# A change to a kernel

A Trainium2 kernel in raw Bass. Each change is traced through the code before it is run; then its result is given, and at the end why.

## The inputs

The reference program's inputs, by name, type and shape:

~~~text
x: float32 [8, 256, 512]
ctx_2048: float32 [8, 256, 512]
L0_attn_Wq: float32 [512, 2048]
L0_attn_Wk: float32 [512, 512]
L0_attn_Wv: float32 [512, 512]
L0_attn_Wo: float32 [2048, 512]
L0_attn_bo: float32 [512]
L0_xattn_ssm_kernel: float32 [32, 512]
L0_xattn_D: float32 [32]
L0_ffn_w_gate_up: float32 [4096, 512]
L0_ffn_w_proj: float32 [512, 2048]
~~~

## The kernel

This version passes the check below. Parts that the changes do not touch are left out, as marked.

~~~python
import itertools
from contextlib import ExitStack
import concourse.bass as bass
import numpy as np
from concourse import mybir
F32 = mybir.dt.float32
F16 = mybir.dt.float16
BF16 = mybir.dt.bfloat16
I32 = mybir.dt.int32
U16 = mybir.dt.uint16
ALU = mybir.AluOpType
ACT = mybir.ActivationFunctionType
# ... lines 13 to 16 left out
B, S, D = 8, 256, 512
TT = S // P
DB = D // P
NH, NG, DH = 32, 8, 64
# ... lines 21 to 23 left out
K_UNITS = KV // (2 * P)
UNITS = K_UNITS + NG
LATE = 3
EARLY = UNITS - LATE
KEY_UNITS = {0: 0, 5: 1}
QUERY_UNITS = {n: g for g, n in enumerate(n for n in range(UNITS) if n not in KEY_UNITS)}
# ... lines 30 to 66 left out
def decoder_layer(nc, x, ctx_pairs, wq, wk, wv, wo, bo, kern, dcoef, w_gu, w_p, rope_cos, rope_sin, key_bias, query_bias,
                  ident, out):
    x2_d = nc.dram_tensor("x2_scratch", (B * S, D), F32).ap()
    halves_d = nc.dram_tensor("unit_halves", (UNITS, 4, HALF, REP, S), F16).ap()
# ... lines 71 to 82 left out
    with ExitStack() as stack:
# ... lines 84 to 88 left out
        bank = stack.enter_context(nc.psum_tensor("bank", [P, 8, 512], F32))
# ... lines 90 to 158 left out
                sb3 = sb_in(p3)
                outT16 = outT[:].bitcast(U16)
                stage = hbuf[:, TT:, :].rearrange("p a d -> p (a d)").rearrange("p (l s) -> p l s", l=LB)
                hid = sb3("hid", [P, 2, HB, S])
                hn_hi = sb3("hn_hi", [P, HB, S], F16)
                silu = sb3("silu", [P, 2, 2 * S])
                odd_halves = sb3("odd_halves", [P, 2 * DB, S], F16)
                token_halves = sb3("token_halves", [P, TT, 2, D], F16)
                sqsum = sb3("sqsum", [P, 2, 2 * S])
                sumT = sb3("sumT", [P, S])
                mean = sb3("mean", [P, S // SQ])
                rms = sb3("rms", [P, S // SQ])
                rmsT = sb3("rmsT", [P, S])
                ones = sb3("ones", [P, P])
                square = toep[:, 0:2, :]
                pairs = cpair[:].rearrange("p a c n -> p (a c n)").bitcast(F16)
                even_hi, even_lo = [pairs[:, v * DB * S:(v + 1) * DB * S].rearrange("p (k s) -> p k s", k=DB) for v in range(2)]
                even_halves = pairs[:, 0:2 * DB * S].rearrange("p (k s) -> p k s", k=2 * DB)
                h3_halves = (even_halves, odd_halves)
                h3_hi, h3_lo = (even_hi, odd_halves[:, 0:DB]), (even_lo, odd_halves[:, DB:])
                tail_hi, tail_lo = [guT[:, k, :].bitcast(F16).rearrange("p (c s) -> p c s", c=HB) for k in range(2)]
                hn_lo = kv[:].rearrange("p a c n -> p (a c n)").bitcast(F16)[:, 0:HB * S].rearrange("p (c s) -> p c s", c=HB)
        hT_hi, hT_lo = hT_halves[:, 0:DB], hT_halves[:, DB:]
        row_halves = parts[:, RING - 1].rearrange("p a h s -> p (a h s)").bitcast(F16).rearrange("p (i v d) -> p i v d", i=TT, v=2)
        wq_raw = region_o[:].rearrange("p (c k n) -> p c k n", c=Q_PIECES, k=DB)
        wo_parts = region_o[:].bitcast(F16).rearrange("p (c v r n) -> p c v r n", v=2, c=O_PIECES, n=D)
        wo_hi = [wo_parts[:, c, 0] for c in range(O_PIECES)]
        wo_lo = [wo_parts[:, c, 1] for c in range(O_PIECES)]
        wo_slots = region_o[:].rearrange("p (c r n) -> p c r n", c=O_PIECES, n=D)
        wo_raw = ([wo_slots[:, c + O_SHIFT] for c in range(O_PIECES - O_SHIFT)]
                  + [wffn[:, 2 * c + 2:2 * c + 4, :] for c in range(O_SHIFT)])
        wk_raw = region_c[:, 0:DB * KV].rearrange("p (k n) -> p k n", k=DB)
        wv_raw = region_c[:, DB * KV:2 * DB * KV].rearrange("p (k n) -> p k n", k=DB)
        scores_end = 3 * REP * CAUSAL
        sc = region_c[:, 0:scores_end].rearrange("p (n c) -> p n c", n=3)
        rsumT = region_c[:, scores_end + S:]
        sc_first = sc[:, :, 0:REP * S].rearrange("p n (h s) -> p n h s", h=REP)
        sc_second = sc[:, :, REP * S:].rearrange("p n (h s) -> p n h s", h=REP)
        bias_rows = slice(2 * HALF, 2 * HALF + BIAS_ROWS)
        biased = slice(0, 2 * HALF + BIAS_ROWS)
        key_bias_s = xres[:, 0, 0:S // 2].bitcast(F16)
        kpad = ctx_lo[0:HM, CB // 2:].rearrange("p c s -> p (c s)").bitcast(F32)[:, 0:P + D]
        early_squares = ctx_hi[:, CB // 2:].rearrange("p c s -> p (c s)").bitcast(F32).rearrange("p (n c) -> p n c", c=P)
        wo_square, wo_ones = wffn[:, 0, 0:P], wffn[:, 0, P:2 * P]
        wffn_parts = wffn[:].rearrange("p t n -> p (t n)").bitcast(BF16).rearrange("p (v t n) -> p v t n", v=2, t=WQT)
        w_by, w_ternary = wffn_parts[:, 0], wffn_parts[:, 1]
        CUT_SLOT, LAST_IN_CUT = 2, 5
        HALVES = (slice(0, WQT // 2), slice(WQT // 2, WQT))
        cut_from = CUT_SLOT * REP * CAUSAL
        w_cut = region_c[:, cut_from:cut_from + WQT * 512 // 2].bitcast(BF16).rearrange("p (t n) -> p t n", t=WQT)
        def value_half(t, g, v):
            return v_s[:, t, g * DH + v * SQ:g * DH + (v + 1) * SQ]
        I_K, I_V, I_O = 0, 3, 6
        I_Q = (1, 2, 4, 5)
        TOP_AT = ((7, 0), (6, 0), (7, 2), (7, 3), (7, 0), (7, 1), (1, 0))
        q_cols = [slice(c * (NH * DH // Q_PIECES), (c + 1) * (NH * DH // Q_PIECES)) for c in range(Q_PIECES)]
        o_rows = [slice(c * (CB // O_PIECES), (c + 1) * (CB // O_PIECES)) for c in range(O_PIECES)]
        first_keys, later_keys = slice(0, KV // K_UNITS), slice(KV // K_UNITS, KV)
        k_first, k_later = slice(NH * DH, NH * DH + KV // K_UNITS), slice(NH * DH + KV // K_UNITS, NH * DH + KV)
        v_cols = slice(NH * DH + KV, NH * DH + 2 * KV)
        WEIGHTS = {
            I_K: (wk_raw[:, :, first_keys], w_hi[:, :, k_first], w_lo[:, :, k_first]),
            I_V: (wv_raw, w_hi[:, :, v_cols], w_lo[:, :, v_cols]),
            **{n: (wq_raw[:, c], w_hi[:, :, cols], w_lo[:, :, cols]) for c, (n, cols) in enumerate(zip(I_Q, q_cols))},
        }
        BY_ROWS = range(I_K + 1, I_O)
        WO_BY_MAX, WO_BY_ROWS = (0, 1, 3), (6, 7, 2, 4, 5)
        def square_and_ones(n):
            return (early_squares[:, n], early_squares[:, SCALES]) if n != I_O else (wo_square, wo_ones)
        key_bias_in = sem("key_bias_in")
        bo_in = sem("bo_in")
        ident_in = sem("ident_in")
        rope_in = sem("rope_in")
        kern_in = sem("kern_in")
        w_in = [sem(f"w_in{n}") for n in range(2 + Q_PIECES)]
        wo_in = [sem(f"wo_in{n}") for n in range(O_PIECES)]
        xin_in = sem("xin_in")
        xres_in = sem("xres_in")
        wffn_in = sem("wffn_in")
        wpiece_done = sem("wpiece_done")
        wo_row_summed = sem("wo_row_summed")
        wmax_done = sem("wmax_done")
        squared = sem("squared")
        row_summed = sem("row_summed")
        row_squared = sem("row_squared")
        top_filled = sem("top_filled")
        wscale_step = sem("wscale_step")
        w_hi_done = sem("w_hi_done")
        w_lo_done = sem("w_lo_done")
        later_keys_hi_done = sem("later_keys_hi_done")
        later_keys_lo_done = sem("later_keys_lo_done")
        wo_hi_done = sem("wo_hi_done")
        wo_lo_done = sem("wo_lo_done")
        undo_done = sem("undo_done")
        kpad_step = sem("kpad_step")
        kpad_stored = sem("kpad_stored")
        fills = sem("fills")
        ln_step = sem("ln_step")
        var_done = sem("var_done")
        rstd_done = sem("rstd_done")
        ln_done = sem("ln_done")
        t_filled = sem("t_filled")
        hT_hi_done = sem("hT_hi_done")
        hT_lo_done = sem("hT_lo_done")
        hT_in = sem("hT_in")
        v_filled = sem("v_filled")
        unit_filled = sem("unit_filled")
        unit_turned = sem("unit_turned")
# ... lines 267 to 270 left out
        unit_in = [sem(f"unit_in{n}") for n in range(UNITS)]
# ... lines 272 to 293 left out
        quant_step = sem("quant_step")
        spread_done = sem("spread_done")
        quant_stored = sem("quant_stored")
        x2r_in = [sem(f"x2r_in{n}") for n in range(2)]
        tern_in = sem("tern_in")
        qT_free = sem("qT_free")
        qT_last_free = sem("qT_last_free")
        h2_done = sem("h2_done")
        t2_filled = sem("t2_filled")
        qT_done = sem("qT_done")
        toep_in = [sem(f"toep_in{p}") for p in range(AHEAD)]
        kv_ready = sem("kv_ready")
        y_filled = sem("y_filled")
        y_first_filled = sem("y_first_filled")
        y_free = sem("y_free")
        halved = sem("halved")
        mix_done = sem("mix_done")
        ones_done = sem("ones_done")
        first_staged = sem("first_staged")
        first_mixed = sem("first_mixed")
        staged = sem("staged")
        to_filled = sem("to_filled")
        planes_done = sem("planes_done")
        planes_in = sem("planes_in")
        rows_done = sem("rows_done")
        x3_done = sem("x3_done")
        h3_done = sem("h3_done")
        t3_filled = sem("t3_filled")
        h3_hi_done = sem("h3_hi_done")
        h3_lo_done = sem("h3_lo_done")
        h3_in = sem("h3_in")
        up_filled = sem("up_filled")
        silu_done = sem("silu_done")
        hid_done = sem("hid_done")
        square_done = sem("square_done")
        sqsum_done = sem("sqsum_done")
        sqsum_joined = sem("sqsum_joined")
        sum_filled = sem("sum_filled")
        sum_turned = sem("sum_turned")
        rms_turned = sem("rms_turned")
        mean_done = sem("mean_done")
        rms_done = sem("rms_done")
        hn_done = sem("hn_done")
        hn_hi_done = sem("hn_hi_done")
        hn_lo_done = sem("hn_lo_done")
        down_filled = sem("down_filled")
        y_done = sem("y_done")
        out_stored = sem("out_stored")
        N_ROPE = 2
        FIRST_QUANT_STORES, QUANT_STORES = 16 * (1 + FIRST_PT), 16 * (1 + WQT - GUT)
        FIRST_LOADS, LOADS = 16 * (1 + FIRST_PT // PT_OF_BLOCK), 16 * 2
# ... lines 345 to 351 stand in the diff
        FIRST_OUT, FIRST_TURN3, OUT = 0, 2, 6
        TAIL_SUM_AT, TAIL_BOTH = 5, 3 * HB // 4
        PLACED_K, PLACED_Q = 16 * 3, 16 * 2
        QUANT_STEPS = 11
        THRESHOLDS, DIGITS = 4, 8
        TURN = 512
        GU_TURNS = 2 * HID // TURN
        TURNS = GU_TURNS + HID // TURN
        SC_BANKS, PV_BANKS, SUM_BANK, WO_BANKS = (0, 1, 2), (3, 6), 7, (4, 5)
        def unit_bank(n):
            return SC_BANKS[(n + 2) % 3] if n < EARLY else WO_BANKS[(n - EARLY) % 2]
        FIRST_BANKS = (2, 0, 1, 5, 6, 3, 4, 5, 4, 5)
        AHEAD_BANKS = (4, 5, 4)
        def pv_bank(g):
            return PV_BANKS[g % 2]
        STORES = UNITS // 2
        X2_BANKS, X2_EARLY = SC_BANKS, (B - 1) * TT
        X2_LOADS = (range(0, 6), range(6, X2_EARLY))
        X2_BEHIND_OUTPUT = {3: range(0, 3), 5: range(8, 11), 6: range(11, X2_EARLY)}
        X2_BEHIND_VALUES = {6: range(3, 5), 7: range(5, 8)}
        X2_BEHIND_NORMALISE = {4: range(0, 4), 5: range(4, 7), 6: range(7, 9), 7: range(9, X2_EARLY)}
        def x2_bank(n):
            return X2_BANKS[n % 3] if n < X2_EARLY else (PV_BANKS[1], SUM_BANK)[n - X2_EARLY]
        def turned_x2(n):
            heads = slice(n % TT * (HM // TT), (n % TT + 1) * (HM // TT))
            return (bank[:, x2_bank(n), :].rearrange("p (l h r) -> p l h r", l=LB, r=HD), qT[:, :, n // TT, heads, :])
        LAST_X2 = B * TT - 1
        passed = sem("passed")
        def wait_apart(eng, signal, value):
            eng.wait_ge(signal, value)
            eng.sem_inc(passed, 1)
        block = stack.enter_context(nc.Block())
        @block.sync
        def _(sp):
            def load_x(b):
                sp.dma_start(xin[:], x_t[b]).then_inc(xin_in, 16)
            def load_residual(b):
                sp.dma_start(xres[:], x_t[b]).then_inc(xres_in, 16)
            def load_p_block(block, tiles):
                sp.dma_start(wffn[:, tiles, :].rearrange("p a (c d) -> p (a c) d", d=S), p_t[block]).then_inc(wffn_in, 16)
            def load_first_ffn():
                sp.dma_start(wffn[:, 0:WQT - FIRST_PT, :], gu_tiles[:, 0:WQT - FIRST_PT, :]).then_inc(wffn_in, 16)
                for block in range(FIRST_PT // PT_OF_BLOCK):
                    start = WQT - FIRST_PT + PT_OF_BLOCK * block
                    load_p_block(block, slice(start, start + PT_OF_BLOCK))
            def load_ffn(f):
                sp.dma_start(wffn[:, 0:GUT, :], gu_t[f - 1]).then_inc(wffn_in, 16)
                load_p_block(f + 1, slice(GUT, WQT))
            def store_p_tile(block, half, t):
                sp.dma_start(pq_t[block, :, 2 * half:2 * half + 2, :],
                             w_ternary[:, t, :].rearrange("p (c d) -> p c d", d=S)).then_inc(quant_stored, 16)
# ... lines 403 to 436 left out
            def store_unit(b, n):
                sp.wait_ge(unit_lo_done, UNITS * b + n + 1)
# ... lines 439 to 461 left out
            def place_early(b):
                place_units(b, range(EARLY))
# ... lines 464 to 467 left out
            for n in range(2, UNITS):
# ... lines 469 to 473 left out
                for c in WO_BEHIND_UNIT.get(n, ()):
# ... lines 475 to 492 left out
            def late_units(b):
                for n in range(EARLY, UNITS):
# ... lines 495 to 528 left out
            place_units(B - 1, range(EARLY, EARLY + 1))
            next_residual(B - 1, 4 * TT * (B - 1) + 2 * TT)
            for n in range(EARLY + 1, UNITS):
# ... lines 532 to 536 left out
            sp.wait_ge(unit_filled, UNITS * B)
# ... lines 538 to 579 left out
        def _(pe):
# ... lines 581 to 595 left out
            def project(b, n, first=False, to=None, between=None):
                if n == 0 and not first and to is None:
                    pe.wait_ge(hT_in, 16 * TT * (b - 1))
                elif n == 0:
                    pe.wait_ge(hT_lo_done, TT * (b + 1))
                elif to is not None and n == 2:
                    pe.wait_ge(unit_turned, UNITS * b + 1)
                elif first and n in (6, 7):
                    pe.wait_ge(v_ready, n - 5)
                elif first and n >= 8:
                    pe.wait_ge(unit_turned, n - 1)
                elif not first and 3 <= n < EARLY:
                    pe.wait_ge(unit_turned, UNITS * b + n - 2)
                elif not first and n >= EARLY + TT:
                    pe.wait_ge(unit_turned, UNITS * b + n - 1)
                elif not first and n >= EARLY:
                    pe.wait_ge(v_ready, TT * b + n - EARLY + 1)
                col = NH * DH + 2 * P * KEY_UNITS[n] if n in KEY_UNITS else 2 * P * QUERY_UNITS[n]
                if to is None:
                    to = FIRST_BANKS[n] if first else unit_bank(n)
                for t in range(2):
                    if t and between is not None:
                        top(between)
                    mm = feature_tile(bank[:, to, t * S:(t + 1) * S], col + t * P)
                mm.then_inc(unit_filled, 1)
            def project_values(b, i, first):
                if not first:
                    pe.wait_ge(wo_undone, TT * (b - 1) + i + 1)
                elif i == 1:
                    pe.wait_ge(unit_turned, 4)
# ... lines 626 to 630 left out
            def scores(b, g, first=False):
# ... lines 632 to 636 left out
                else:
                    pe.wait_ge(unit_turned, 3 if first else UNITS * b + EARLY)
# ... lines 639 to 656 left out
            def values(b, g, first):
                pe.wait_ge(masked, NG * b + g + 1)
                if g == 0 and first:
                    pe.wait_ge(unit_turned, 6)
# ... lines 661 to 680 left out
            def output(b, g):
                pe.wait_ge(ctx_lo_done, NG * b + g + 1)
                for i in range(TT) if g else reversed(range(TT)):
                    if g == 0:
                        pe.wait_ge(unit_turned, UNITS * (b + 1) - i)
                    cols = slice(i * P, (i + 1) * P)
                    mm = split_product(bank[:, WO_BANKS[i], :],
                                       [((ctx_hi[:, c, cols], ctx_lo[:, c, cols]), (wo_hi[g][:, c - 2 * g, :], wo_lo[g][:, c - 2 * g, :]))
                                        for c in (2 * g, 2 * g + 1)], g == 0, g == NG - 1)
                    if g == NG - 1:
                        mm.then_inc(wo_filled, 1)
            def filler(b, step):
                if step < TT:
                    project_values(b, step, False)
                elif step < TT + LATE:
                    project(b, EARLY + step - TT)
                else:
                    output(b, step - WO_AFTER)
            def attend(b):
# ... lines 700 to 707 left out
                for n in range(EARLY):
                    project(b + 1, n)
                    if n < len(left):
                        output(b, left[n])
# ... lines 712 to 718 left out
            def last_batch():
                b = B - 1
                for step in range(STEPS):
# ... lines 722 to 724 left out
                    for n in X2_BEHIND_OUTPUT.get(step - WO_AFTER, ()):
# ... lines 726 to 730 left out
                    for n in X2_BEHIND_VALUES.get(step - 2, ()):
                        turn_x2(n)
                for g in range(STEPS - WO_AFTER, NG):
                    output(b, g)
                    for n in X2_BEHIND_OUTPUT.get(g, ()):
                        turn_x2(n)
            def top(n):
                where, part = TOP_AT[n]
                square, ones = square_and_ones(n)
                if n in BY_ROWS:
                    pe.wait_ge(row_squared, n)
                    if n > I_Q[0]:
                        pe.wait_ge(wscale_step, SCALE_STEPS * (n - 1) + 1)
                else:
                    pe.wait_ge(squared, 1 if n == I_K else 2)
                if n == I_O:
                    pe.wait_ge(fills, 4)
                pe.matmul(bank[:, where, part * P:(part + 1) * P], ones, square, start=True, stop=True).then_inc(top_filled, 1)
            def first_batch():
                pe.wait_ge(fills, 3)
                top(I_K)
                pe.wait_ge(ident_in, 16)
                for i in range(TT):
                    turn(0, i)
                top(I_Q[0])
                pe.wait_ge(w_lo_done, I_K + 1)
                project(0, 0, True, between=I_Q[1])
                top(I_V)
                pe.wait_ge(w_lo_done, I_Q[0] + 1)
                project(0, 1, True)
                project(0, 2, True)
                pe.wait_ge(w_lo_done, I_Q[1] + 1)
                project(0, 3, True)
                top(I_Q[2])
                project(0, 4, True)
                pe.wait_ge(later_keys_lo_done, 1)
                project(0, 5, True)
                pe.wait_ge(w_lo_done, I_V + 1)
                project_values(0, 0, True)
                scores(0, 0, True)
                top(I_Q[3])
                project_values(0, 1, True)
                scores(0, 1, True)
                pe.wait_ge(w_lo_done, I_Q[2] + 1)
                for n in range(6, 8):
                    project(0, n, True)
                for step in range(2, STEPS):
                    if step == 3:
                        pe.wait_ge(w_lo_done, I_Q[3] + 1)
                    if 3 <= step < 5:
                        project(0, step + 5, True)
                    if 6 <= step < 6 + len(AHEAD_BANKS):
                        project(1, step - 6, to=AHEAD_BANKS[step - 6])
                    if step < NG:
                        scores(0, step, True)
                    if step == 5:
                        pe.wait_ge(unit_turned, UNITS)
                        for i in range(TT):
# ... lines 789 to 804 stand in the diff
            last_batch()
            def convolve_some(n, batches, rows):
                p = n % 2
                for l in rows:
                    dst = bank[:, 4 * p + l, :].rearrange("p (b c) -> p b c", c=HD * HD)[:, batches, 0:NP]
                    for m in range(l + 1):
                        d = l - m
                        mm = pe.matmul(dst, toep[:, n, d * P:(d + 1) * P], kv[:, p, m * B + batches.start:m * B + batches.stop, :],
                                       start=(m == 0), stop=(m == l))
                return mm
            def convolve(h, n):
                pe.wait_ge(kv_ready, h + 1)
                convolve_some(n, slice(0, B), range(LB)).then_inc(y_filled, 1)
            pe.wait_ge(qT_free, X2_EARLY)
            pe.wait_ge(pv_free, NG * B)
            convolve(0, 0)
            pe.wait_ge(kv_ready, 2)
            pe.wait_ge(wo_undone, TT * B)
            convolve_some(1, slice(0, B), (0, 1))
            for n in range(X2_EARLY, B * TT):
                turn_x2(n)
            pe.wait_ge(qT_free, LAST_X2)
            convolve_some(1, slice(0, B), (2,))
            pe.wait_ge(qT_last_free, 1)
            convolve_some(1, slice(0, B), (3,)).then_inc(y_filled, 1)
            for h in range(2, AHEAD):
                pe.wait_ge(y_free, h - 1)
                convolve(h, h)
            with pe.Fori(1, HM // AHEAD - 1) as q:
                for n in range(AHEAD):
                    pe.wait_ge(y_free, AHEAD * q + n - 1)
                    convolve(AHEAD * q + n, n)
            for n in range(AHEAD - 1):
                pe.wait_ge(y_free, HM - AHEAD + n - 1)
                convolve(HM - AHEAD + n, n)
            def turn_out_tile(i, to):
                for k in range(LB):
                    mm = pe.transpose(bank[:, to + i, k * P:(k + 1) * P], stage[:, k, i * P:(i + 1) * P], ident_s[:])
                mm.then_inc(to_filled, 1)
            def turn_out(b):
                pe.wait_ge(staged, b + 1)
                for i in range(TT):
                    turn_out_tile(i, OUT)
            def turn_h3_tile(b, i, to):
                pe.wait_ge(h3_done, TT * b + i + 1)
                for k in range(DB):
                    mm = pe.transpose(bank[:, to + i, k * P:(k + 1) * P], hbuf[:, i, k * P:(k + 1) * P], ident_s[:])
                mm.then_inc(t3_filled, 1)
            def turn_h3(b):
                for i in range(TT):
                    turn_h3_tile(b, i, OUT)
# ... lines 856 to 945 left out
        def _(act):
# ... lines 947 to 966 left out
            def high_wo(c):
                if c == 0:
                    act.wait_ge(wscale_step, SCALE_STEPS * (I_O + 1))
                    act.wait_ge(wo_in[0], 16)
                if c >= O_SHIFT:
                    act.wait_ge(wo_lo_done, c - O_SHIFT + 1)
                act.activation(wo_hi[c], wo_raw[c], ACT.Copy, scale=wscale[:, I_O:I_O + 1]).then_inc(wo_hi_done, 1)
# ... lines 974 to 978 left out
            def high_unit(b, n, first=False):
                act.wait_ge(unit_summed, UNITS * b + n + 1)
# ... lines 981 to 998 left out
            def attend(b):
                for step in range(STEPS):
# ... lines 1001 to 1012 left out
                    if 2 <= step < 2 + LATE:
                        high_unit(b, EARLY + step - 2)
# ... lines 1015 to 1020 left out
                for n in range(EARLY):
# ... lines 1022 to 1029 left out
            def last_batch():
                b = B - 1
                for step in range(STEPS):
# ... lines 1033 to 1038 left out
                    for n in X2_BEHIND_OUTPUT.get(step - WO_AFTER, ()):
# ... lines 1040 to 1042 left out
                    if 2 <= step < 2 + LATE:
                        high_unit(b, EARLY + step - 2)
                    for n in X2_BEHIND_VALUES.get(step - 2, ()):
                        take_x2(n)
                high_ctx(b, NG - 1, False)
                for g in range(STEPS - WO_AFTER, NG):
                    for n in X2_BEHIND_OUTPUT.get(g, ()):
                        take_x2(n)
                for n in range(X2_EARLY, LAST_X2):
                    take_x2(n)
            def sum_rows(n):
                raw, hi, _ = WEIGHTS[n]
                act.wait_ge(w_in[n], 16)
                act.activation(hi, raw, ACT.Square, accum_out=wmax[:, n:n + 1]).then_inc(row_summed, 1)
                act.wait_ge(row_summed, n)
                act.activation(square_and_ones(n)[0], ident_s[:], ACT.Copy, scale=wmax[:, n:n + 1]).then_inc(row_squared, 1)
            def first_batch():
                act.wait_ge(ident_in, 16)
                act.activation(first_silu[:], ident_s[:, 0:1], ACT.Square)
                sum_rows(I_Q[0])
                high_weight(I_K)
                for i in range(TT):
                    high(0, i)
                high_weight(I_Q[0])
                sum_rows(I_Q[1])
                sum_rows(I_V)
                high_weight(I_Q[1])
                sum_rows(I_Q[2])
                high_unit(0, 0, True)
                high_weight(I_V)
                act.activation(w_hi[:, :, k_later], wk_raw[:, :, later_keys], ACT.Copy, scale=wscale[:, I_K:I_K + 1]
                               ).then_inc(later_keys_hi_done, 1)
                high_unit(0, 1, True)
                sum_rows(I_Q[3])
                high_unit(0, 2, True)
                round_share(0)
                high_weight(I_Q[2])
                high_unit(0, 3, True)
                take_values(0, 0)
                soften(0, 0)
                high_unit(0, 4, True)
                take_values(0, 1)
                high_weight(I_Q[3])
                high_unit(0, 5, True)
                soften(0, 1)
                high_unit(0, 6, True)
                for step in range(2, STEPS):
                    if step == 5:
                        for i in range(TT):
                            high(1, i, WO_BANKS[0])
                    if step < NG:
                        soften(0, step)
                    if step >= 3:
# ... lines 1096 to 1102 stand in the diff
                    if 7 <= step < 7 + len(AHEAD_BANKS):
                        high_unit(1, step - 7)
                high_ctx(0, NG - 1, True)
                for c in range(O_SHIFT + 1):
                    high_wo(c)
                for n in range(len(AHEAD_BANKS), EARLY):
                    for c in range(2 * n - 3, 2 * n - 1):
                        if c < O_PIECES:
                            high_wo(c)
                    if n == EARLY - 2:
                        for tiles in HALVES:
                            spread(0, gthr, w_cut, THRESHOLDS, tiles)
                    if n == EARLY - 1:
                        act.wait_ge(wo_lo_done, O_PIECES)
                        for tiles in HALVES:
                            spread(0, gscale, w_by, THRESHOLDS, tiles)
                    high_unit(1, n)
            first_batch()
            with act.Fori(1, B - 1) as b:
                attend(b)
            last_batch()
            act.wait_ge(quant_stored, QUANT_STORES * (SHARES - 1) + FIRST_QUANT_STORES)
            for n in range(TURNS):
                act.wait_ge(y_filled, n * (HM // TURNS) + 2)
                if n:
                    act.wait_ge(tern_in, 16 * n)
                if n < GU_TURNS:
                    rows = slice(n * TURN, (n + 1) * TURN)
                    act.dma_start_transpose(guT[:, :, rows], guq_d[rows]).then_inc(tern_in, 16)
                else:
                    cols = slice((n - GU_TURNS) * TURN, (n - GU_TURNS + 1) * TURN)
                    act.dma_start_transpose(pT[:, cols.start // P:cols.stop // P, :], pq_d[:, cols]).then_inc(tern_in, 16)
            def stage_out(b):
                act.copy(stage.rearrange("p l (h r) -> p l h r", r=HD),
                         outT[:, :, bass.ds(b, 1), :, :].rearrange("p l a h r -> p l (a h) r")).then_inc(staged, 1)
            def split_out(b):
                for i in range(TT):
                    tokens = outT16[:, :, bass.ds(b, 1), i * (HM // TT):(i + 1) * (HM // TT)]
                    act.copy(out_planes[:, i],
                             tokens.rearrange("p l a h (r v) -> p v l (a h r)", v=2)).then_inc(planes_done, 1)
            def join_rows(b, i):
                act.wait_ge(planes_in, 16 * TT * (b - 1))
                act.wait_ge(x3_done, TT * (b - 1) + i + 1)
                act.copy(out_rows[:, i].bitcast(U16).rearrange("p (d v) -> p v d", v=2), token_planes[:, i]).then_inc(rows_done, 1)
            def high3(b, p, at=OUT):
                for i in range(TT):
                    act.wait_ge(t3_filled, TT * b + i + 1)
                    act.activation(h3_hi[p][:, :, i * P:(i + 1) * P], bank[:, at + i, :].rearrange("p (k s) -> p k s", k=DB),
                                   ACT.Copy, scale=ACT_SCALE).then_inc(h3_hi_done, 1)
            def square_of(b, p, n, first):
                act.wait_ge(hid_done, HB // 2 * b + n + 1)
# ... lines 1154 to 1203 left out
        def _(dve):
# ... lines 1205 to 1223 left out
            def rotate(b, n, first=False, to=None):
                if to is None:
                    to = FIRST_BANKS[n] if first else unit_bank(n)
                src = bank[:, to, :].rearrange("p (a s) -> p a s", a=2)
                slot = parts[:, n % RING]
                dve.wait_ge(unit_filled, UNITS * b + n + 1)
                if n >= RING or not first:
                    dve.wait_ge(unit_lo_done, UNITS * b + n - RING + 1 if n >= RING else UNITS * b)
                dve.tensor_tensor(slot[:, 0], src, cos_s[:].unsqueeze(1).to_broadcast([P, 2, S]), ALU.mult)
                dve.scalar_tensor_tensor(slot[:, 1, 0], src[:, 1], -1.0, sin_s[:], ALU.mult, ALU.mult)
                dve.tensor_tensor(slot[:, 1, 1], src[:, 0], sin_s[:], ALU.mult).then_inc(unit_turned, 1)
# ... lines 1235 to 1252 left out
            def output(b, i, dst=None):
                if i == 0:
                    dve.wait_ge(xres_in, 16 * (b + 1))
                dve.wait_ge(wo_filled, TT * b + i + 1)
                scratch = ctx32[:].rearrange("p a h s -> p (a h s)")[:, i * D:(i + 1) * D]
                dve.scalar_tensor_tensor(scratch, bank[:, WO_BANKS[i], :], undo_o[:], bo_s[:], ALU.mult, ALU.add
                                         ).then_inc(wo_undone, 1)
                dve.wait_ge(wo_undone, TT * b + i + 1)
                dve.tensor_tensor(xres[:, i, :] if dst is None else dst, xres[:, i, :], scratch, ALU.add).then_inc(x2_ready, 1)
# ... lines 1262 to 1268 left out
            def find_scale(n):
                one = slice(n, n + 1)
                where, part = TOP_AT[n]
# ... lines 1272 to 1275 left out
                floor = 2.0 ** -50 if n in (I_V, I_O) else W_FLOOR
# ... lines 1277 to 1311 left out
            def largest_of_wo(c):
                n = WO_BY_MAX.index(c)
                dve.wait_ge(wo_in[c], 16)
                dve.tensor_reduce(wmax_piece[:, n:n + 1], wo_raw[c], AX_XY, ALU.max, apply_absolute_value=True
                                  ).then_inc(wpiece_done, 1)
            def largest_row_of_wo():
                dve.wait_ge(wo_row_summed, len(WO_BY_ROWS) + 1)
                dve.tensor_reduce(wmax[:, I_O:I_O + 1], wmax_row[:], AX_X, ALU.max).then_inc(wmax_done, 1)
                square(I_O)
            def low_wo(c):
                dve.wait_ge(wo_hi_done, c + 1)
                dve.scalar_tensor_tensor(wo_lo[c], wo_raw[c], wscale[:, I_O:I_O + 1], wo_hi[c], ALU.mult, ALU.subtract
                                         ).then_inc(wo_lo_done, 1)
# ... lines 1325 to 1359 left out
            def low_unit(b, n):
                dve.wait_ge(unit_hi_done, UNITS * b + n + 1)
                dve.tensor_tensor(halves[:, n % 2, 1], parts[:, n % RING, 0], halves[:, n % 2, 0], ALU.subtract
                                  ).then_inc(unit_lo_done, 1)
            def attend(b):
                for step in range(STEPS):
                    if step == 0:
                        find_below(b - 1)
                    if 2 <= step < 2 + LATE:
                        rotate(b, EARLY + step - 2)
# ... lines 1370 to 1375 left out
                    if 2 <= step < 2 + LATE:
                        low_unit(b, EARLY + step - 2)
# ... lines 1378 to 1389 left out
                for n in range(EARLY):
                    if n == 1:
                        find_above(b)
                    rotate(b + 1, n)
                    if n:
                        low_unit(b + 1, n - 1)
                    if n == 2:
                        for i in range(TT):
                            output(b, i)
                low_unit(b + 1, EARLY - 1)
# ... lines 1400 to 1411 left out
            def last_batch():
                b = B - 1
                for step in range(STEPS):
# ... lines 1415 to 1418 left out
                    if 2 <= step < 2 + LATE:
                        rotate(b, EARLY + step - 2)
                    if step >= 2:
                        normalise(b, step - 2, False)
                    if 2 <= step < 2 + LATE:
                        low_unit(b, EARLY + step - 2)
# ... lines 1425 to 1429 left out
                    for n in X2_BEHIND_NORMALISE.get(step - 2, ()):
                        standardise_x2(n)
                for i in range(TT):
                    output(b, i, x2r[:, X2_EARLY + i, :])
# ... lines 1434 to 1437 left out
                for n in range(X2_EARLY, B * TT):
                    standardise_x2(n)
            def first_batch():
                prepare(0, 0)
                dve.wait_ge(ident_in, 16)
                largest(I_K)
                prepared(0)
                find_scale(I_K)
                find_scale(I_Q[0])
                low_weight(I_K)
                for i in range(TT):
                    low(0, i)
                low_weight(I_Q[0])
                find_scale(I_Q[1])
                lay_bias(0)
                dve.wait_ge(rope_in, 16 * N_ROPE)
                rotate(0, 0, True)
                find_scale(I_V)
                low_weight(I_Q[1])
                rotate(0, 1, True)
                low_unit(0, 0)
                rotate(0, 2, True)
                low_unit(0, 1)
                low_later_keys()
                low_weight(I_V)
                find_scale(I_Q[2])
                rotate(0, 3, True)
                low_unit(0, 2)
                rotate(0, 4, True)
                low_weight(I_Q[2])
                find_scale(I_Q[3])
                low_unit(0, 3)
                lay_bias(1)
                rotate(0, 5, True)
                low_unit(0, 4)
                dve.memset(kpad[:, 0:P], 0.0).then_inc(kpad_step, 1)
                dve.wait_ge(kern_in, 32)
                dve.tensor_tensor(kpad[:, P:P + 1], kpad[:, P:P + 1], dcol[:], ALU.add).then_inc(kpad_step, 1)
                low_weight(I_Q[3])
                low_unit(0, 5)
                rotate(0, 6, True)
                rotate(0, 7, True)
                low_unit(0, 6)
                for step in range(2, STEPS):
                    if 3 <= step < 5:
                        rotate(0, step + 5, True)
                    if step == 2:
                        prepare(1, TT)
                    if step == 5:
                        for i in range(TT):
# ... lines 1488 to 1493 stand in the diff
                    if step < Q_PIECES:
# ... lines 1495 to 1511 stand in the diff
                        if c == O_PIECES - 3:
                            find_thresholds(0)
                    if n > len(AHEAD_BANKS):
                        low_unit(1, n - 1)
                    if n == EARLY - 1:
                        dve.wait_ge(bo_in, 16)
                        for i in range(TT):
                            output(0, i)
                low_unit(1, EARLY - 1)
                find_above(0)
            first_batch()
            with dve.Fori(1, B - 1) as b:
                attend(b)
            last_batch()
            dve.wait_ge(t2_filled, LAST_X2 + 1)
            src, dst = turned_x2(LAST_X2)
            dve.tensor_copy(dst[:, :, :, 0:HD], src)
            dve.tensor_copy(dst[:, :, :, HD:WRAP], src[:, :, :, 0:WRAP - HD]).then_inc(qT_last_free, 1)
            dve.wait_ge(qT_free, LAST_X2)
            dve.wait_ge(qT_last_free, 1)
            dve.sem_inc(mix_done, 1)
            def mix(h, p, first=False):
                dve.wait_ge(y_filled, h + 1)
                mix_behind(h, p, slice(0, LB * B))
                if not first:
                    dve.wait_ge(mix_done, h)
                mix_ahead(h, p, slice(0, LB * B)).then_inc(y_free, 1)
            def views(h, p, b):
                y = bank[:, 4 * p:4 * p + 4, :].rearrange("p l (b x) -> p (l b) x", b=B)
                q = qT[:, :, :, bass.ds(h, 1), :].rearrange("p l b a r -> p (l b) (a r)")
                return y[:, b], q[:, b], prod[:, p, b]
            def windows(v, offset, by):
                return bass.AP(v.tensor, v.offset + offset, [*v.ap[0:-1], *by])
            def mix_behind(h, p, b):
                y, q, slots = views(h, p, b)
                behind = ND * HD
                same = windows(q, 0, [[0, ND - 1], [1, HD]])
                dve.tensor_tensor(windows(slots, behind + 1, [[HD + 1, ND - 1], [1, HD]]), windows(y, HD, [[HD, ND - 1], [1, HD]]),
                                  same, ALU.mult)
                opposite = windows(y, ND * HD, [[1, ND]])
                dve.tensor_tensor(windows(slots, behind, [[HD + 1, ND]]), opposite, windows(q, ND, [[1, ND]]), ALU.mult)
                dve.tensor_tensor(windows(slots, HD * HD - ND, [[1, ND]]), opposite, windows(q, 0, [[1, ND]]), ALU.mult)
            def mix_ahead(h, p, b):
                y, q, slots = views(h, p, b)
                ahead = [[HD, ND], [1, HD]]
                return dve.tensor_tensor(windows(slots, 0, ahead), windows(y, 0, ahead), windows(q, 0, [[1, ND], [1, HD]]), ALU.mult)
            def gather(h, p, b=slice(0, LB * B), terms=ND):
                if terms == ND:
                    dve.wait_ge(halved, h + 1)
                slots = views(h, p, b)[2]
# ... lines 1562 to 1692 left out
        def _(pool):
# ... lines 1694 to 1703 left out
            def add_parts(b, n):
                slot = parts[:, n % RING]
                pool.wait_ge(unit_turned, UNITS * b + n + 1)
# ... lines 1707 to 1726 left out
            def attend(b):
                for step in range(STEPS):
# ... lines 1729 to 1732 left out
                    if 2 <= step < 2 + LATE:
                        add_parts(b, EARLY + step - 2)
# ... lines 1735 to 1741 left out
                for n in range(EARLY):
# ... lines 1743 to 1750 left out
            def last_batch():
                b = B - 1
                early, rest = slice(0, X2_EARLY), slice(X2_EARLY, B * TT)
                for step in range(STEPS):
# ... lines 1755 to 1758 left out
                    if 2 <= step < 2 + LATE:
                        add_parts(b, EARLY + step - 2)
                    if step == 6:
                        keep_x2(b - 1, 4 * TT * b + 2 * TT)
                        pool.wait_ge(unit_filled, UNITS * B)
# ... lines 1764 to 1773 left out
            def first_batch():
# ... lines 1775 to 1787 left out
                for step in range(2, STEPS):
# ... lines 1789 to 1803 left out
                    if 6 <= step < 6 + len(AHEAD_BANKS):
# ... lines 1805 to 1807 left out
                for n in range(len(AHEAD_BANKS), EARLY):
# ... lines 1809 to 1903 left out
~~~

## The check

Each version is built for the chip and then run in the instruction-level simulator with its race detector on. The run must end, and the outputs must be finite and agree with the reference within bounds. A version can fail by a data race, a semaphore race, a deadlock, NaN or inf, wrong values, a read of memory that it has not written, or a refusal by the build. The simulator fills memory that was never written with NaN and refuses most reads of bytes that still belong to an earlier tile.

## Change 1, to the kernel above

~~~diff
--- before.py
+++ after.py
@@ -345,7 +345,7 @@
         STEPS = NG + 2
         WO_AFTER = 5
         WO_SEEN = 4
-        WO_BEHIND_UNIT = {2: (0,), 8: (1, 6), 9: (7, 2, 4, 5, 3)}
+        WO_BEHIND_UNIT = {2: (0,), 8: (1, 6), 9: (3, 7, 2, 4, 5)}
         OUT_AT = HB // 2 - 3
         ROWS_AT = (3, 4)
         FIRST_OUT_AT, FIRST_TURN3_AT = 3, 6
@@ -789,16 +789,14 @@
                             turn(1, i, WO_BANKS[0])
                     values(0, step - 2, True)
                 pe.wait_ge(tanh_done, NG)
-                project(1, len(AHEAD_BANKS))
-                top(I_O)
-                for n in range(len(AHEAD_BANKS) + 1, EARLY + 1):
-                    if n < EARLY:
-                        project(1, n)
-                    if n == 4:
-                        pe.wait_ge(unit_turned, UNITS + len(AHEAD_BANKS))
-                    for g in range(2 * (n - 4), 2 * (n - 3)):
-                        pe.wait_ge(wo_lo_done, g + 1)
-                        output(0, g)
+                for n in range(len(AHEAD_BANKS), EARLY):
+                    project(1, n)
+                    if n == len(AHEAD_BANKS) + 1:
+                        top(I_O)
+                pe.wait_ge(unit_turned, UNITS + len(AHEAD_BANKS))
+                for g in range(NG):
+                    pe.wait_ge(wo_lo_done, g + 1)
+                    output(0, g)
             first_batch()
             with pe.Fori(1, B - 1) as b:
                 attend(b)
@@ -1096,7 +1094,7 @@
                         high_ctx(0, step - 3, True)
                     if step < 5:
                         high_unit(0, step + 5, True)
-                    for c in {7: (6,), 8: (7, 2), 9: (4, 5)}.get(step, ()):
+                    for c in {6: (6,), 7: (7,), 8: (2, 4), 9: (5,)}.get(step, ()):
                         sum_wo_rows(c)
                     if step == NG + 1:
                         square_wo_maxima()
@@ -1488,6 +1486,8 @@
                             low(1, i, WO_BANKS[0])
                     if 6 <= step < 6 + len(AHEAD_BANKS):
                         rotate(1, step - 6, to=AHEAD_BANKS[step - 6])
+                    if step == 7:
+                        largest_of_wo(1)
                     normalise(0, step - 2, True)
                     if step < 5:
                         low_unit(0, step + 5)
@@ -1495,17 +1495,20 @@
                         lay_bias(step)
                     if step == 3:
                         prepared(1)
-                    for c in {5: (0,), 7: (1,), 9: (3,)}.get(step, ()):
+                    for c in {5: (0,), 7: (3,)}.get(step, ()):
                         largest_of_wo(c)
-                    if 7 <= step < 7 + len(AHEAD_BANKS):
+                    if 7 <= step < NG + 1:
                         low_unit(1, step - 7)
                 largest_row_of_wo()
+                rotate(1, len(AHEAD_BANKS))
                 find_scale(I_O)
+                low_unit(1, len(AHEAD_BANKS) - 1)
                 dve.wait_ge(wscale_step, SCALE_STEPS * I_O + 3)
                 dve.tensor_scalar(undo_o[:], wpow[:, I_V:I_V + 1], wpow[:, I_O:I_O + 1],
                                   1.0 / (ACT_SCALE * W_TOP * W_TOP * V_DOWN), ALU.mult, ALU.mult).then_inc(undo_done, 1)
                 for n in range(len(AHEAD_BANKS), EARLY):
-                    rotate(1, n)
+                    if n > len(AHEAD_BANKS):
+                        rotate(1, n)
                     for c in range(2 * n - 3 if n > len(AHEAD_BANKS) else 0, 2 * n - 1):
                         if c < O_PIECES:
                             low_wo(c)
~~~

### Trace

1. The diff, in order.
   - `WO_BEHIND_UNIT[9]` reorders the loads of wo pieces: 3 goes first. This touches `wo_raw` slots and the `wo_in[c]` semaphores.
   - PE `first_batch` tail: `project(1, 3..6)` now run together, with `top(I_O)` after unit 4. All eight `output(0, g)` follow. This touches PSUM banks and `top_filled`, `unit_filled`, `unit_turned`, `wo_lo_done`.
   - ACT: `sum_wo_rows` steps become 6:(6), 7:(7), 8:(2,4), 9:(5).
   - DVE: `largest_of_wo(1)` moves ahead of `normalise` at step 7, and piece 3 moves from step 9 to step 7.
   - DVE: `low_unit(1, 2)` leaves step 9 and comes after `find_scale(I_O)`. `rotate(1, 3)` moves ahead of `find_scale(I_O)`.

2. Constants. `KEY_UNITS` and `QUERY_UNITS` give UNITS = 2 + 8 = 10, with EARLY = 7, STEPS = 10, TT = 2 and `len(AHEAD_BANKS)` = 3. The bank of a unit is `SC_BANKS[(n + 2) % 3]`, so unit 3 goes to bank 2, unit 4 to bank 0, unit 5 to bank 1 and unit 6 to bank 2. `TOP_AT[I_O]` is index 6, that is `(1, 0)`: bank 1, columns 0 to 127.

3. wo loads and maxima. Do the orders of the counted increments survive? ACT still sums 6, 7, 2, 4, 5, which matches `WO_BY_ROWS`. DVE still takes 0, 1, 3, which matches `WO_BY_MAX`, and each reads after `dve.wait_ge(wo_in[c], 16)`. Each piece has its own semaphore, so reordering the loads does not let one piece's increment meet another's wait. The guards SP takes before each load are left out and cannot be tested here.

4. Can `largest_of_wo(1)` before `normalise(0, 5)` stall? Piece 1 is loaded behind unit 8, whose low half is `low_unit(0, 8)` at DVE step 3. Piece 3 is behind unit 9, whose `low_unit(0, 9)` is at step 4. Both precede step 7 on the DVE queue, so the printed part shows no cycle.

5. `low_unit` and `rotate`. The range `7 <= step < NG + 1` covers steps 7 and 8, units 0 and 1. Unit 2 follows `find_scale`, and the later loop gives 3 to 5 by `if n > len(AHEAD_BANKS): low_unit(1, n - 1)`, with 6 at the end. Each unit occurs once, in order. `rotate(1, 3)` occurs once, since the loop skips n = 3. For a ring of 3 slots its wait is `unit_lo_done` >= 10 + 3 - 3 + 1 = 11, met by `low_unit(1, 0)`; for 2 slots it is 12, met by `low_unit(1, 1)`; for a ring larger than 3 it is 10. So it needs no later `low_unit`. The value of RING is left out, but a ring of two or more does not deadlock here.

6. Does the new DVE and PE order deadlock? `rotate(1, 3)` waits for `unit_filled` >= 14, given by `project(1, 3)`, which stands before `top(I_O)` on PE and waits only for `unit_turned` >= 11. `top(I_O)` waits for `squared` >= 2, which is signalled from `square(I_O)` in `largest_row_of_wo`, ahead of `rotate(1, 3)`. `find_scale(I_O)` then finds its top. `project(1, 6)` waits for 14, given by that same `rotate(1, 3)`. The outputs wait for `wo_lo_done` from the DVE loop, and the loop's rotates need fills issued earlier and `low_unit` calls that stand earlier on DVE. No cycle appears.

7. Banks 4 and 5 for the outputs. Units 0 to 2 of batch 1 lay in 4, 5, 4. `pe.wait_ge(unit_turned, UNITS + len(AHEAD_BANKS))` = 13 covers their last reads by `rotate`. `output(0, 0)` also asks for 10 - i, which is lower. This closes.

8. Bank 2: `project(1, 6)` overwrites unit 3. The wait 10 + 6 - 2 = 14 is met at the last read of `rotate(1, 3)`. `mm.then_inc(unit_filled, 1)` and the rotate's final `.then_inc(unit_turned, 1)` sit on the engine instructions themselves. This closes.

9. Bank 1: `top(I_O)` writes columns 0 to 127 and DVE's `find_scale(I_O)` is its consumer, through `where, part = TOP_AT[n]`. Next on PE comes `project(1, 5)`, whose first tile writes `bank[:, 1, 0:256]`. What holds that write until `find_scale` has read? In `project`, with b = 1, n = 5, `first` false and `to` None, the branch is `elif not first and 3 <= n < EARLY: pe.wait_ge(unit_turned, UNITS * b + n - 2)`, a wait for 13. Counts 11, 12 and 13 come from `rotate(1, 0)`, `rotate(1, 1)` and `rotate(1, 2)` at DVE steps 6, 7 and 8, all before `largest_row_of_wo()` and `find_scale(I_O)`. The wait is met before the top is even written, so it orders nothing about its read.

10. Did the old order have another guard? It ran `project(1, 4)`, then `pe.wait_ge(wo_lo_done, 1)` and 2 with outputs 0 and 1, and only then `project(1, 5)`. `wo_lo_done` comes from `low_wo(0)`, which waits for `wo_hi_done`. `high_wo(0)` waits for `act.wait_ge(wscale_step, SCALE_STEPS * (I_O + 1))`, the last scale step. So `wo_lo_done` >= 1 implied that the read of bank 1 was over. The change puts every such wait after `project(1, 6)`, and the guard is gone.

11. Could the next unit's wait help? `project(1, 6)` needs 14, and `rotate(1, 3)` now precedes `find_scale`; in any case it comes after `project(1, 5)` on PE. The call between the two is plain `project(1, 5)` with `between` None. Whether `feature_tile` holds a wait is in lines left out, but its printed arguments are only a destination and a column. The printed readers of the other tops rely on explicit waits, in `top` itself (`wscale_step`) or in the callers, such as `w_lo_done` in `first_batch`.

12. The consequence. After `top_filled` rises, DVE begins its read of bank 1 while PE streams unit 5's matmuls into the same bank, all quadrants, columns 0 to 127 included. The Trainium skill's PSUM page states that a TensorE write and a VectorE read in one bank and quadrant at the same time are a collision raised as an error, not arbitrated. If PE wins outright, the scale is taken from projection sums, with finite wrong values. Either way, read and overwrite are unordered.

13. Does bank 1 hold anything live when `top(I_O)` starts? It is a score bank, and `pe.wait_ge(tanh_done, NG)` precedes the whole block, as it did before. Unit 4 is in bank 0, so placing the top behind it is harmless.

14. Weighing. The maxima, ring slots, banks 2, 4 and 5, and the absence of a cycle all close on printed waits; the guards of the loads are left out. Bank 1 does not: `project(1, 5)` waits for a count already reached before `find_scale(I_O)`, and nothing printed orders its write after that read. It follows `top(I_O)` immediately on PE, so the overlap should be met on an ordinary schedule and the race detector is expected to report it before any output is compared. The forecast is a data race on PSUM bank 1; wrong values would be only the second symptom.

Verdict before the run: it fails with a data race (chance of passing: 5 in 100).

### Result

The version failed with a data race.

~~~text
PsumBankConflict: PSUM bank conflict (core 0): DVE READ(bank) and the earlier PE WRITE(bank) both use PSUM bank 1, partitions 0-31, and nothing orders them: the earlier instruction is PE instruction #650 and engine DVE is only synchronized with PE instructions through #647.
Prior Instruction I-1489 :  PE Matmult out=[dt.float32@bank_set+512:[[4096, 128], [1, 256]]] in=[dt.float16@hT_halves_set:[[2048, 128], [1, 256]], dt.float16@w_lo_set+2304:[[12288, 128], [1, 128]]] start_tensor_calc=False stop_tensor_calc=False tile_size=(128, 128) tile_position=(0, 0) 
Current Instruction I-6675 : DVE TensorReduce wait:S[top_filled]>=7 out=[dt.float32@wtop_set+6:[[7, 128], [1, 1]]] in=[dt.float32@bank_set+512:[[4096, 128], [1, 128]]] op=AluOpType.max axis=AxisListType.X  update:S[wscale_step]++1
~~~

## Trying a fix

Step 9 found this. DVE's `TensorReduce`, waiting for `top_filled` >= 7, is the read of `find_scale(I_O)`. PE #650 writes bank 1 with `w_lo` column 2304 = 2048 + 256, key unit 5. PE needs that reduction's count, `SCALE_STEPS * I_O + 1`, before `project(1, 5)`.

~~~diff
--- before.py
+++ after.py
@@ -794,4 +794,5 @@
                     if n == len(AHEAD_BANKS) + 1:
                         top(I_O)
+                        pe.wait_ge(wscale_step, SCALE_STEPS * I_O + 1)
                 pe.wait_ge(unit_turned, UNITS + len(AHEAD_BANKS))
                 for g in range(NG):
~~~

The reduction itself raises `wscale_step`, so the wait orders its read before unit 5. It needs only `top(I_O)` and `rotate(1, 3)`, whose fill is already issued, so no cycle appears. The same count form stands in `top` for earlier scales. Later scale steps are likely chained behind the reduction, which keeps the wait free of a semaphore race. The main risk is a fault in the moved tail that this one hid, in left-out guards. Chance of passing: 87 in 100.

The patched version passed the check.

The run confirms the wait: the patched version passed, though it was not run on a chip. It is a cure. Unit 5's write now follows the reduction that reads the top, and bank 1 stays shared. It gives up the overlap of that read with unit 5's matmuls, which one bank cannot offer. Units 3 to 6 still precede the outputs, and every moved load, maximum and rotate is kept. The forecast's chained scale steps rest on left-out lines of `find_scale`.

## Why change 1 failed

The rule, which the Trainium skill's PSUM page also states: two engines' accesses to one bank and quadrant must be ordered. Before the change, the outputs' first `wo_lo_done` wait, behind the last scale step, kept unit 5 off the top. By that page a TensorE write overlapping a VectorE read raises an error and spoils data, so a chip is exposed to harm too; not run.

The trace in hindsight. The forecast was right. Step 9 decided it, and step 10 found the lost guard. Steps 9 and 10 hold; the message confirms both the bank and unit 5 as the writer.

The counts recheck: 10 + 5 - 2 = 13, ring waits 11 and 12, banks 2, 0, 1, 2. The patched version keeps the moved loads, maxima, `rotate(1, 3)` and `low_unit` calls, and its pass settles the doubts of steps 3 to 6 for the simulator.

Left-out lines carried the load guards (steps 3, 4), `RING` (step 5), the body of `square` (step 6), the rest of `find_scale` (step 9), `feature_tile` (step 11), and the lines behind `tanh_done` (step 13). Step 12's wrong scale remains not run.

To carry over. When matmuls are moved together past waits, list for each PSUM bank the wait that held its next write behind the other engine's last read. A wait for a count that can be reached before that read does not order the write after the read.
